# A change to a kernel

A Trainium2 kernel in Tile. Each change is traced through the code before it is run; then its result is given, and at the end why.

## The inputs

The reference program's inputs, by name, type and shape:

~~~text
x: float32 [12500, 128]
src: int32 [212500]
dst: int32 [212500]
edge_weight: float32 [212500]
L0_gnn_W1: float32 [128, 64]
L0_gnn_a_src1: float32 [64]
L0_gnn_a_dst1: float32 [64]
L0_gnn_b1: float32 [64]
L0_gnn_W2: float32 [64, 128]
L0_gnn_a_src2: float32 [128]
L0_gnn_a_dst2: float32 [128]
L0_gnn_b2: float32 [128]
L1_gnn_Wq: float32 [128, 128]
L1_gnn_bq: float32 [128]
L1_gnn_Wk: float32 [128, 128]
L1_gnn_bk: float32 [128]
L1_gnn_Wv: float32 [128, 128]
L1_gnn_bv: float32 [128]
L1_gnn_Wskip: float32 [128, 128]
L1_gnn_bskip: float32 [128]
L1_gnn_Wo: float32 [128, 128]
L1_gnn_bo: float32 [128]
L1_gnn_g1: float32 [128]
L1_gnn_b1: float32 [128]
L1_gnn_Wf1: float32 [128, 512]
L1_gnn_bf1: float32 [512]
L1_gnn_Wf2: float32 [512, 128]
L1_gnn_bf2: float32 [128]
L1_gnn_g2: float32 [128]
L1_gnn_b2: float32 [128]
L2_gnn_Wm: float32 [257, 128]
L2_gnn_bm: float32 [128]
L2_gnn_W1: float32 [256, 128]
L2_gnn_b1: float32 [128]
L2_gnn_W2: float32 [128, 128]
L2_gnn_b2: float32 [128]
~~~

## The kernel

This version passes the check below. Parts that the changes do not touch are left out, as marked.

~~~python
from contextlib import ExitStack
import concourse.bass as bass
import concourse.tile as tile
from concourse import mybir
from concourse.bass import ds
from concourse.masks import make_identity
from concourse._compat import with_exitstack
F32 = mybir.dt.float32
I32 = mybir.dt.int32
BF16 = mybir.dt.bfloat16
F8 = mybir.dt.float8e4
AF = mybir.ActivationFunctionType
ALU = mybir.AluOpType
AX = mybir.AxisListType
SPQ = mybir.EngineType.SP
ACTQ = mybir.EngineType.Activation
N = 12500
E = 212500
P = 128
T = (N + P - 1) // P
NP = T * P
LAST = N - (T - 1) * P
D = 128
HID = 64
H = 8
HD = D // H
FF = 512
CH = (E + P - 1) // P
U = 17
GS = 3
NG = (U + GS - 1) // GS
WB, WF = 3, 3
VW = U + WB + WF
EW = VW * P
RC = (CH + P - 1) // P
CP = RC * P
assert U * T >= CH
K = 16
SP_ = 125
SF = E // SP_
W = 340
NB = E // W
EP = max((U * (T - 1) + U + WF) * P + 1, CP * P)
D3 = 3 * D + 2
GT = 7
XW = D + H
HV = HD + 1
BIG = 1.0e30
FAR = 255.0
LN_EPS = 1e-5
SM_EPS = 1e-16
@with_exitstack
def gnn_kernel(ctx, tc, a, out):
    nc = tc.nc
    V, S, GP, PE, SY = nc.vector, nc.scalar, nc.gpsimd, nc.tensor, nc.sync
    PSUM = bass.MemoryType.PSUM
# ... lines 57 to 63 stand in the diff
    firsts_d = dram.tile([NB, 1], F32, name="firsts_d")
    list_d = dram.tile([T, 1], I32, name="list_d")
    gen_d = dram.tile([NP, XW], F32, name="gen_d")
    nf_d = dram.tile([5, P], BF16, name="nf_d")
    ww_d = dram.tile([3, D], BF16, name="ww_d")
    feat_d = dram.tile([T, 5, EW], BF16, name="feat_d")
    last_d = dram.tile([T, 5, EW], BF16, name="last_d")
    ewf_d = dram.tile([3, CP * P], BF16, name="ewf_d")
    first_d = dram.tile([1, (CP + 16) * P], BF16, name="first_d")
    xd = dram.tile([NP, D], F32, name="xd")
    x2d = dram.tile([NP, 2 * D], F32, name="x2d")
    st_d = dram.tile([T, P, VW * P], F8, name="st_d")
    se_d = dram.tile([T, P, VW * P], F8, name="se_d")
    t1 = dram.tile([NP, HID + 2], F32, name="t1")
# ... lines 78 to 82 left out
    ident = const.tile([P, P], F32, name="ident")
# ... lines 84 to 88 left out
    eps = const.tile([P, 1], F32, name="eps")
    V.memset(eps, LN_EPS)
    jslot_i = const.tile([P, K], I32, name="jslot_i")
    GP.iota(jslot_i, pattern=[[1, K]], base=0, channel_multiplier=0)
    jslot = const.tile([P, K], F32, name="jslot")
    V.tensor_copy(jslot, jslot_i)
    nid_i = const.tile([P, T], I32, name="nid_i")
    GP.iota(nid_i, pattern=[[P, T]], base=0, channel_multiplier=1)
    nid = const.tile([P, T], F32, name="nid")
    V.tensor_copy(nid, nid_i)
    AD = const.tile([P, T], F32, name="AD")
    MX = const.tile([P, T], F32, name="MX")
    RS = const.tile([P, T], F32, name="RS")
    NM = const.tile([P, T], F32, name="NM")
    IDX = const.tile([P, CP], I32, name="IDX")
    FIRST = const.tile([P, CP], BF16, name="FIRST")
    ADX = const.tile([P, T, 3, 2], BF16, name="ADX")
    FLAG = const.tile([P, T], I32, name="FLAG")
    LIST = const.tile([1, T], I32, name="LIST")
    NOV = const.tile([1, 1], I32, name="NOV")
    NCH = const.tile([1, T], I32, name="NCH")
    ROWG = const.tile([P, T], F32, name="ROWG")
    DEGG = const.tile([P, T], F32, name="DEGG")
# ... lines 112 to 117 stand in the diff
        di = ep.tile([SP_, SF], I32, name="di")
        ni = ep.tile([SP_, SF], I32, name="ni")
        si = ep.tile([SP_, SF], I32, name="si")
        SY.dma_start(di, flat(a["dst"]))
        SY.dma_start(si, flat(a["src"]))
        V.memset(ni[:, SF - 1:SF], N)
        SY.dma_start(ni[0:SP_ - 1, :],
                     a["dst"][1:1 + (SP_ - 1) * SF].rearrange("(p f) -> p f", f=SF))
        SY.dma_start(ni[SP_ - 1:SP_, 0:SF - 1],
                     a["dst"][(SP_ - 1) * SF + 1:E].rearrange("(p f) -> p f", p=1))
        df = ep.tile([SP_, SF], F32, name="df")
# ... lines 129 to 140 left out
        GP.iota(pad_i, pattern=[[1, EP - E]], base=4 * NP, channel_multiplier=0)
        pad2 = ep.tile([1, EP - E], F32, name="pad2")
        V.tensor_copy(pad2, pad_i)
        SY.dma_start(tail(dst_e), pad2)
        falls = ep.tile([SP_, SF], F32, name="falls")
        V.tensor_tensor(falls, ni, di, ALU.is_lt)
        nf = ep.tile([SP_, 1], F32, name="nf")
        V.tensor_reduce(nf, falls, AX.X, ALU.max)
        pf = psum([P, P], "mm", "pf")
        PE.matmul(pf[:1, :1], nf, ones[:SP_, :1], start=True, stop=True)
        unsorted = ep.tile([1, 1], I32, name="unsorted")
        V.tensor_copy(unsorted, pf[:1, :1])
# ... lines 153 to 273 stand in the diff
                        accum_out=nblk)
        blk = pool.tile([n, 1], F32, name=name + "bk")
        V.tensor_scalar(blk, nblk, -1.0, 0.0, op0=ALU.add, op1=ALU.max)
        blk_i = pool.tile([n, 1], I32, name=name + "bi")
        V.tensor_copy(blk_i, blk)
        db = pool.tile([n, W], F32, name=name + "db")
        GP.indirect_dma_start(out=db, out_offset=None, in_=blocks,
                              in_offset=bass.IndirectOffsetOnAxis(ap=blk_i[:, 0:1], axis=0))
        j2 = pool.tile([n, W], F32, name=name + "j2")
        within = pool.tile([n, 1], F32, name=name + "wi")
        V.tensor_scalar(j2, db, target, None, op0=ALU.is_lt, op1=ALU.add, accum_out=within)
# ... lines 285 to 418 stand in the diff
            V.tensor_copy(DEGG[:, ds(t, 1)], dg)
            pt = psum([P, P], "mm", "pt")
            PE.transpose(pt[:1, :], dg, ident)
            mxd = pp.tile([1, 1], F32, name="mxd")
            V.reduce_max(mxd, pt[:1, :], AX.X)
            mxi = pp.tile([1, 1], I32, name="mxi")
# ... lines 425 to 431 stand in the diff
    def norm(src, rs, nm):
        st = w_([P, V.BN_STATS_DIM], "st")
        V.bn_stats(st, src)
        mv = w_([P, V.BN_AGGR_DIM], "mv")
        V.bn_aggr(mv, st)
        yield
        S.activation(rs, mv[:, 1:2], AF.Sqrt, bias=eps)
        yield
        V.reciprocal(rs, rs)
        V.tensor_scalar(nm, mv[:, 0:1], rs, -1.0, op0=ALU.mult, op1=ALU.mult)
# ... lines 442 to 444 left out
        S.activation(h, x, AF.Relu, bias=NM[:, t:t + 1], scale=RS[:, t:t + 1])
        return h
    def pre(t, x):
        yield from norm(x, RS[:, t:t + 1], NM[:, t:t + 1])
        h = act_norm(t, x)
        yield
        return h
    def features(src, t, c=D):
# ... lines 453 to 459 left out
    def transposed(src, cols=D):
        pt = psum([P, 512], "mm", "pt")
        PE.transpose(pt[:cols, :P], src, ident)
        yield
        o = w_([P, P], "tp", bufs=4)
        S.copy(o[:cols, :], pt[:cols, :P])
        yield
        return o[:cols, :]
# ... lines 468 to 476 left out
    def rows(t):
        return slice(t * P, (t + 1) * P)
    def gat_begin(t, hT, wx, c, table):
        pm = psum([P, 512], "mm", "pm")
        PE.matmul(pm[:, :c + 2], hT, wx, start=True, stop=True)
        yield
        r = w_([P, D + 2], "gr")
        S.copy(r[:, :c], pm[:, :c])
        V.memset(r[:, c:c + 1], 1.0)
        V.tensor_copy(r[:, c + 1:c + 2], pm[:, c:c + 1])
        SY.dma_start(table[rows(t), :], r[:, :c + 2])
        am = w_([P, 2], "am")
        V.tensor_copy(am[:, 0:1], pm[:, c + 1:c + 2])
        e0 = w_([P, 1], "e0")
        V.tensor_add(e0, r[:, c + 1:c + 2], am[:, 0:1])
        V.scalar_tensor_tensor(am[:, 1:2], e0, 0.2, e0, op0=ALU.mult, op1=ALU.max)
        V.tensor_copy(AD[:, t:t + 1], am[:, 0:1])
        V.tensor_copy(MX[:, t:t + 1], am[:, 1:2])
        rest = w_([P, 2], "amr")
        V.tensor_copy(ADX[:, t, 0, :], am)
        V.tensor_tensor(rest, am, ADX[:, t, 0, :], ALU.subtract)
        V.tensor_copy(ADX[:, t, 1, :], rest)
        V.tensor_tensor(ADX[:, t, 2, :], rest, ADX[:, t, 1, :], ALU.subtract)
    def gat_end(r, c, bias):
        z = w_([P, 1], "z")
        V.tensor_scalar_add(z, r[:, c:c + 1], SM_EPS)
        V.reciprocal(z, z)
# ... lines 504 to 534 stand in the diff
        S.activation(o, o, AF.Relu)
        yield
        oT = yield from transposed(o, HID)
        yield from gat_begin(t, oT, w2x, D, t2)
    def after_gat2(t, r, x):
        o = gat_end(r, D, b02)
        xx = w_([P, 2 * D], "xx")
        V.tensor_add(xx[:, :D], x, o)
        V.tensor_add(xx[:, D:], xx[:, :D], bn2)
        SY.dma_start(x2d[rows(t), :], xx)
        yield
        hT = yield from transposed((yield from pre(t, xx[:, :D])))
        pm = psum([P, 512], "mm", "pm")
# ... lines 548 to 551 left out
        q, rest = pm[:, :D], w_([P, D], "rest")
# ... lines 553 to 576 left out
        pt = psum([P, 512], "mm", "pt")
# ... lines 578 to 580 left out
        hT = w_([P, 2 * P], "ha")
# ... lines 582 to 588 left out
        rs, nm = w_([P, 1], "rs"), w_([P, 1], "nm_")
        yield from norm(po, rs, nm)
        y = w_([P, D], "y")
        S.activation(y, po, AF.Identity, bias=nm, scale=rs)
        yield
        pt = psum([P, 512], "mm", "pt")
# ... lines 595 to 607 left out
        p2 = psum([P, 512], "mm", "p2")[:, :D]
        PE.matmul(p2, yT, ident, start=True, stop=False)
# ... lines 610 to 616 left out
        S.activation(u, p2, AF.Identity, bias=nm2, scale=rs2)
# ... lines 618 to 621 left out
        hT = yield from transposed((yield from pre(t, u)))
        pm = psum([P, 512], "mm", "pm")
# ... lines 624 to 630 left out
        hT = yield from transposed(act_norm(t, x))
        pm = psum([P, 512], "mm", "pm")
# ... lines 633 to 674 left out
    def listed(table, c, begin, chunk, wid, ew=False, dt=F32):
        with tc.tile_pool(name="loop", bufs=1) as lp, tc.tile_pool(name="edge", bufs=1) as ed:
# ... lines 677 to 814 left out
        acc, ew, ed = st["acc"][:, :D], st["ew"], st["ed"]
        for j in range(K):
            V.scalar_tensor_tensor(g[:, j, :], st["ww"], ew[:, j:j + 1], g[:, j, :],
                                   op0=ALU.mult, op1=ALU.add)
# ... lines 819 to 837 left out
                     saturate=False)
    def per_node(f, c, n):
        pm = by4("pm", "pm_st")
        PE.matmul(pm[:, :n, :].rearrange("p j e -> p (j e)"), NF, f[:, c * P:(c + n) * P],
                  start=True, stop=True)
        return pm
    def per_edge(f, c, n):
        pm = by4("pm", "pm_se")
        for j in range(n):
            PE.matmul(pm[:, j, :], f[:, (c + j) * P:(c + j + 1) * P], NF, start=True, stop=True)
# ... lines 848 to 853 stand in the diff
        banks = {}
        source, width = None, D
        made = True
        def __init__(self):
            self.rhs, self.gs, self.f, self.fa, self.x, self.n0 = {}, {}, {}, {}, {}, {}
            self.st, self.se = {}, {}
        def load(self, u):
            yield
        def load2(self, u):
            yield
# ... lines 864 to 932 left out
        def ends(self, t, post):
# ... lines 934 to 939 left out
            yield from post(t, r, self.x.pop(t, None))
        def listed_too(self, t, r):
            w = self.wids
            V.copy_predicated(r[:, :w], FLAG[:, t:t + 1].to_broadcast([P, w]), self.gt[:, :w])
        def summed(self, acc, w):
            pool = self.pool
            r3 = pool.tile([P, 2, XW], F32, name="r3")
            S.copy(r3[:, :, :w], acc[:, w:3 * w].rearrange("p (i c) -> p i c", i=2))
            yield
            r = pool.tile([P, XW], F32, name="r")
# ... lines 950 to 956 stand in the diff
                tc.tile_pool(name="ps_" + name, bufs=1, space=PSUM) as pp, tc.manual_schedule():
            ps_now, w.pool, w.table, w.wid, w.dt, w.wids = (pp, w.banks), pool, table, wid, dt, wids
            cal = {}
            def at(r, rank, g):
                cal.setdefault(r, []).append((rank, g))
            for u in range(T):
                r0 = u * RU
                at(r0 - RU, 0, w.load(u))
                at(r0 + RU - 4, 0, w.load2(u))
                for i, _ in enumerate(groups_of(u)):
                    at(r0 - RU + i * RG, 0, w.gather(u, i))
                    at(r0 + i * RG, 5, w.e1(u, i))
                    if w.e2_at is not None:
                        at(r0 + w.e2_at[i], 4, w.e2(u, i))
                if w.chain_at is not None:
                    at(r0 + w.chain_at, 3, w.chain(u))
                n = len(w.batches(u))
                rt = r0 + w.tile_at
                at(rt - RU, 0, w.tile_load(u))
                at(rt, 0, w.x_load(u))
# ... lines 977 to 982 stand in the diff
                live.sort(key=lambda g: g[0])
                live = [g for g in live if next(g[1], live) is not live]
                r += 1
    def nodes_of(pool, u):
        f = pool.tile([5, EW], BF16, name="fe", bufs=2)
        SY.dma_start(f[:, :U * P], feat_d[u, :, WB * P:(WB + U) * P])
        if u > 0:
            SY.dma_start(f[:, U * P:(U + WF) * P], feat_d[u - 1, :, (WB + U) * P:])
        if u + 1 < T:
            SY.dma_start(f[:, (U + WF) * P:], feat_d[u + 1, :, :WB * P])
        return f
    def spread(u, f, sts, c, n, each):
# ... lines 995 to 997 left out
        lo = max(c, U - WB)
        if u + 1 < T and lo < c + n:
            todo.append((u + 1, lo, U + WF + lo - (U - WB), c + n - lo))
        pm = {}
        lag = 0 if f is None else 2
        for i in range(len(todo) + lag):
            if i >= lag:
                t, c0, at, m = todo[i - lag]
# ... lines 1006 to 1008 left out
            if lag and 1 <= i <= len(todo):
                _, _, at, m = todo[i - 1]
# ... lines 1011 to 1068 left out
        pb = pb[:, :k * r].rearrange("p (s r) -> p s r", s=k)
# ... lines 1070 to 1089 left out
        def load(self, u):
            if self.made:
                self.f[u] = None
                self.st[u] = self.node_hots(u)
            else:
                self.f[u] = nodes_of(self.pool, u)
            yield
# ... lines 1097 to 1120 left out
                am = self.am[u] = pool.tile([P, U, 2], F32, name="am", bufs=3)
# ... lines 1122 to 1146 left out
            lo = self.lo[u] = pool.tile([P, U, 2], F32, name="lo")
# ... lines 1148 to 1181 left out
        bufs, source, width = 17, x2d, 2 * D
# ... lines 1183 to 1190 left out
        def load(self, u):
            self.st[u] = self.node_hots(u)
            for t in (u, u + 1):
                if t < T and t not in self.q:
                    self.q[t] = self.pool.tile([P, 3 * D], BF16, name="q", bufs=5)
                    SY.dma_start(self.q[t], tq[rows(t), :])
            yield
# ... lines 1198 to 1252 left out
    class maximum(Pass):
        feats, bufs, source, made, keep = last_d, 14, xd, False, False
# ... lines 1255 to 1259 left out
        def load(self, u):
            pool = self.pool
            e0, n = u * U * P, chunks_of(u) * P
            w = self.w[u] = pool.tile([9, U * P], BF16, name="w", bufs=3)
            for i in range(3):
                SY.dma_start(w[3 * i:3 * i + 3, :n], ewf_d[:, e0:e0 + n])
            n0 = self.n0[u] = pool.tile([P, U * P], BF16, name="n0", bufs=3)
            SY.dma_start(n0[:, :n], first_d[0, P + e0:P + e0 + n].partition_broadcast(P))
            yield
        def e1(self, u, i):
# ... lines 1270 to 1285 left out
            pt = by4("x", "pt_f")
# ... lines 1287 to 1299 left out
            return r
    class total(maximum):
        bufs, made = 24, True
        tile_at = 10
        banks = {"acc": 2, "mm": 2}
        def load(self, u):
            yield
        def e1(self, u, i):
            c0, m = groups_of(u)[i]
            for j in range(m):
# ... lines 1310 to 1316 stand in the diff
    edge_pass("attn", tkv, D + XW, F32, XW, attn(), after_attn)
    with tc.tile_pool(name="wwp", bufs=1) as wp:
        ww = wp.tile([P, D], F32, name="ww")
        SY.dma_start(ww, a["L2_gnn_Wm"][2 * D, :].partition_broadcast(P))
        def with_ww(g, mk, ng, st):
            st["ww"] = ww
            max_chunk(g, mk, ng, st)
        plain_listed(ts_, 3 * D, -BIG, True, with_ww)
    edge_pass("max", ts_, 3 * D, BF16, D + 1, maximum(), after_max)
    plain_listed(th, D3, 0.0, False, sum_chunk)
    edge_pass("sum", th, D3, BF16, D + 1, total(), after_sum)
def sort_edges(tc, a, dram, psum, ident, tri, src_e, ew_e, dst_e):
    nc = tc.nc
    V, S, G, PE, SY = nc.vector, nc.scalar, nc.gpsimd, nc.tensor, nc.sync
    B = SP_
# ... lines 1332 to 1334 left out
    def at(ix):
        return bass.IndirectOffsetOnAxis(ap=ix[:, 0:1], axis=0)
    def col(ap, e, n):
        return ap[ds(e, n)].rearrange("(p o) -> p o", o=1)
    with tc.tile_pool(name="sort", bufs=1) as sp:
        low = sp.tile([B, B], F32, name="low")
        V.memset(low, 1.0)
        G.affine_select(out=low, in_=low, compare_op=ALU.is_gt, fill=0.0, base=0,
                        pattern=[[-1, B]], channel_multiplier=1)
# ... lines 1344 to 1353 left out
            same = sp.tile([B, B], F32, name="same")
# ... lines 1355 to 1360 left out
            c0 = sp.tile([B, 1], F32, name="c0")
# ... lines 1362 to 1372 left out
        cnt = sp.tile([P, T], F32, name="cnt")
        SY.dma_start(cnt, cnt_d.rearrange("(p t) o -> p (t o)", p=P))
        run = sp.tile([P, T], F32, name="run")
        V.tensor_tensor_scan(run, cnt, zero, 0.0, op0=ALU.add, op1=ALU.add)
        pt = psum([P, P], "mm", "pt")
# ... lines 1378 to 1383 left out
        V.tensor_tensor_scan(runs, tots, zrow, 0.0, op0=ALU.add, op1=ALU.add)
        V.tensor_sub(runs, runs, tots)
        pb = psum([P, P], "mm", "pb")
        PE.transpose(pb[:, :1], runs, ident[:1, :1])
        base = sp.tile([P, 1], F32, name="base")
        V.tensor_copy(base, pb[:, :1])
        V.tensor_sub(run, run, cnt)
        V.tensor_scalar(run, run, base, None, op0=ALU.add)
# ... lines 1392 to 1437 left out
~~~

## The check

Each version is built for the chip and then run in the instruction-level simulator with its race detector on. The run must end, and the outputs must be finite and agree with the reference within bounds. A version can fail by a data race, a semaphore race, a deadlock, NaN or inf, wrong values, a read of memory that it has not written, or a refusal by the build. The simulator fills memory that was never written with NaN and refuses most reads of bytes that still belong to an earlier tile. Tile gives a tile its slot at its first write; tiles of one tag take their slots in the order in which the code first writes them, while other ready work may be reordered; a deadlock over slots is found when the kernel is built.

## Change 1, to the kernel above

~~~diff
--- before.py
+++ after.py
@@ -57,7 +57,7 @@
     dram = ctx.enter_context(tc.tile_pool(name="dram", bufs=1, space=bass.MemoryType.DRAM))
     const = ctx.enter_context(tc.tile_pool(name="const", bufs=1))
     psp = tc.tile_pool(name="ps", bufs=2, space=PSUM)
-    ps_now = psp.__enter__(), {"mm": 2, "b": 3}
+    ps_now = psp.__enter__(), {"mm": 2, "b": 2, "t": 2, "h": 2}
     src_e = dram.tile([EP, 1], F32, name="src_e")
     ew_e = dram.tile([EP, 1], F32, name="ew_e")
     dst_e = dram.tile([EP, 1], F32, name="dst_e")
@@ -112,6 +112,65 @@
     def psum(shape, tag, name):
         pool, banks = ps_now
         return pool.tile(shape, F32, tag=tag, name=name, bufs=banks[tag])
+    def load(name, shape, src):
+        w = const.tile(shape, F32, name="w_" + name)
+        S.dma_start(w, src)
+        return w
+    def mat(name):
+        return load(name, list(a[name].shape), a[name])
+    def line(ap):
+        return ap.rearrange("(o n) -> o n", o=1)
+    def col(name):
+        return load(name, [P, 1], a[name].rearrange("(p o) -> p o", o=1))
+    def row(name):
+        n = a[name].shape[0]
+        return load(name, [P, n], a[name].partition_broadcast(P))
+    w1x = const.tile([P, HID + 2], F32, name="w1x")
+    w2x = const.tile([HID, D + 2], F32, name="w2x")
+    avs = {}
+    for wx, cols, n in ((w1x, HID, "1"), (w2x, D, "2")):
+        S.dma_start(wx[:, :cols], a["L0_gnn_W" + n])
+        avs[n] = const.tile([cols, 2], F32, name="av" + n)
+        for i, c in enumerate(("src", "dst")):
+            S.dma_start(avs[n][:, i:i + 1],
+                        a[f"L0_gnn_a_{c}{n}"].rearrange("(p o) -> p o", o=1))
+    xpool = tc.tile_pool(name="xin", bufs=1)
+    xp = xpool.__enter__()
+    xs_in = []
+    for t0 in range(0, T, GT):
+        x = xp.tile([P, GT, D], F32, name=f"x{t0}")
+        n = min(GT, T - 1 - t0)
+        S.dma_start(x[:, :n, :],
+                    a["x"][t0 * P:(t0 + n) * P, :].rearrange("(t p) c -> p t c", p=P))
+        if n < GT:
+            V.memset(x[:, n, :], 0.0)
+            S.dma_start(x[:LAST, n, :], a["x"][(T - 1) * P:N, :])
+        xs_in.append(x)
+    wqkv = const.tile([P, 3 * D], F32, name="wqkv")
+    bqkv = const.tile([1, 3 * D], F32, name="bqkv")
+    for i, c in enumerate("qkv"):
+        S.dma_start(wqkv[:, i * D:(i + 1) * D], a["L1_gnn_W" + c])
+        S.dma_start(bqkv[:, i * D:(i + 1) * D], line(a["L1_gnn_b" + c]))
+    b01, b02 = row("L0_gnn_b1"), row("L0_gnn_b2")
+    wskip, wo = mat("L1_gnn_Wskip"), mat("L1_gnn_Wo")
+    wf1 = mat("L1_gnn_Wf1")
+    wf2 = load("wf2", [P, FF // P, D], a["L1_gnn_Wf2"].rearrange("(k p) c -> p k c", p=P))
+    bskip = col("L1_gnn_bskip")
+    bf1 = load("bf1", [P, FF // P], a["L1_gnn_bf1"].rearrange("(k p) -> p k", p=P))
+    bo = load("bo", [1, D], line(a["L1_gnn_bo"]))
+    bf2 = load("bf2", [1, D], line(a["L1_gnn_bf2"]))
+    g1, bn1, g2, bn2 = col("L1_gnn_g1"), col("L1_gnn_b1"), row("L1_gnn_g2"), row("L1_gnn_b2")
+    wres = const.tile([P, D], F32, name="wres")
+    bres = const.tile([1, D], F32, name="bres")
+    wd = load("wd", [P, D], a["L2_gnn_Wm"][0:D, :])
+    ws = load("ws", [P, D], a["L2_gnn_Wm"][D:2 * D, :])
+    bm = row("L2_gnn_bm")
+    wa = load("wa", [P, D], a["L2_gnn_W1"][0:D, :])
+    wb = load("wb", [P, D], a["L2_gnn_W1"][D:2 * D, :])
+    bh = load("bh", [P, 1], a["L2_gnn_b1"].rearrange("(p o) -> p o", o=1))
+    wu, bu = mat("L2_gnn_W2"), row("L2_gnn_b2")
+    wwr = const.tile([1, D], F32, name="wwr")
+    S.dma_start(wwr, a["L2_gnn_Wm"][2 * D:2 * D + 1, :])
     with tc.tile_pool(name="edges", bufs=1) as ep:
         flat = lambda ap: ap.rearrange("(p f) -> p f", p=SP_)
         dflat = lambda t: t[0:E, :].rearrange("(p f) o -> p (f o)", p=SP_)
@@ -153,121 +212,28 @@
         r_unsorted = nc.values_load(unsorted[0:1, 0:1], min_val=0, max_val=SP_)
     with tc.If(r_unsorted > 0):
         sort_edges(tc, a, dram, psum, ident, None, src_e, ew_e, dst_e)
-    def load(name, shape, src):
-        w = const.tile(shape, F32, name="w_" + name)
-        SY.dma_start(w, src)
-        return w
-    def mat(name):
-        return load(name, list(a[name].shape), a[name])
-    def line(ap):
-        return ap.rearrange("(o n) -> o n", o=1)
-    def col(name):
-        return load(name, [P, 1], a[name].rearrange("(p o) -> p o", o=1))
-    def row(name):
-        n = a[name].shape[0]
-        return load(name, [P, n], a[name].partition_broadcast(P))
-    w1x = const.tile([P, HID + 2], F32, name="w1x")
-    w2x = const.tile([HID, D + 2], F32, name="w2x")
-    SY.dma_start(w1x[:, :HID], a["L0_gnn_W1"])
-    SY.dma_start(w2x[:, :D], a["L0_gnn_W2"])
-    wqkv = const.tile([P, 3 * D], F32, name="wqkv")
-    bqkv = const.tile([1, 3 * D], F32, name="bqkv")
-    for i, c in enumerate("qkv"):
-        SY.dma_start(wqkv[:, i * D:(i + 1) * D], a["L1_gnn_W" + c])
-        SY.dma_start(bqkv[:, i * D:(i + 1) * D], line(a["L1_gnn_b" + c]))
-    S.mul(wqkv[:, :D], wqkv[:, :D], float(HD) ** -0.5)
-    S.mul(bqkv[:, :D], bqkv[:, :D], float(HD) ** -0.5)
-    b01, b02 = row("L0_gnn_b1"), row("L0_gnn_b2")
-    wskip, wo = mat("L1_gnn_Wskip"), mat("L1_gnn_Wo")
-    wf1 = mat("L1_gnn_Wf1")
-    wf2 = load("wf2", [P, FF // P, D], a["L1_gnn_Wf2"].rearrange("(k p) c -> p k c", p=P))
-    bskip = col("L1_gnn_bskip")
-    bf1 = load("bf1", [P, FF // P], a["L1_gnn_bf1"].rearrange("(k p) -> p k", p=P))
-    bo = load("bo", [1, D], line(a["L1_gnn_bo"]))
-    bf2 = load("bf2", [1, D], line(a["L1_gnn_bf2"]))
-    g1, bn1, g2, bn2 = col("L1_gnn_g1"), col("L1_gnn_b1"), row("L1_gnn_g2"), row("L1_gnn_b2")
-    wres = const.tile([P, D], F32, name="wres")
-    bres = const.tile([1, D], F32, name="bres")
-    wd = load("wd", [P, D], a["L2_gnn_Wm"][0:D, :])
-    ws = load("ws", [P, D], a["L2_gnn_Wm"][D:2 * D, :])
-    bm = row("L2_gnn_bm")
-    wa = load("wa", [P, D], a["L2_gnn_W1"][0:D, :])
-    wb = load("wb", [P, D], a["L2_gnn_W1"][D:2 * D, :])
-    bh = load("bh", [P, 1], a["L2_gnn_b1"].rearrange("(p o) -> p o", o=1))
-    wu, bu = mat("L2_gnn_W2"), row("L2_gnn_b2")
-    with tc.tile_pool(name="fold", bufs=1) as fp:
-        pt = psum([P, P], "mm", "pt")
-        PE.transpose(pt, wskip, ident)
-        wt = fp.tile([P, D], F32, name="wst")
-        V.tensor_copy(wt, pt)
-        pv = psum([P, P], "mm", "pv")
-        PE.matmul(pv, wt, wo, start=True, stop=True)
-        V.tensor_add(wres, pv, ident)
-        pv = psum([P, P], "mm", "pv")
-        PE.matmul(pv[:1, :], bskip, wo, start=True, stop=True)
-        V.tensor_add(bres, pv[:1, :], bo)
-        for wx, rows_, cols, n in ((w1x, P, HID, "1"), (w2x, HID, D, "2")):
-            av = fp.tile([cols, 2], F32, name="av" + n)
-            SY.dma_start(av[:, 0:1], a["L0_gnn_a_src" + n].rearrange("(p o) -> p o", o=1))
-            SY.dma_start(av[:, 1:2], a["L0_gnn_a_dst" + n].rearrange("(p o) -> p o", o=1))
-            pt = psum([P, P], "mm", "pt")
-            PE.transpose(pt[:cols, :rows_], wx[:, :cols], ident[:rows_, :rows_])
-            wt = fp.tile([cols, rows_], F32, name="wt" + n)
-            V.tensor_copy(wt, pt[:cols, :rows_])
-            pv = psum([P, P], "mm", "pv")
-            PE.matmul(pv[:rows_, :2], wt, av, start=True, stop=True)
-            V.tensor_copy(wx[:, cols:cols + 2], pv[:rows_, :2])
     def three(pool, x, shape, name):
-        parts, rest = [], x
+        parts = []
         for i in range(3):
             b = pool.tile(shape, BF16, name=f"{name}b{i}")
-            V.tensor_copy(b, rest)
+            S.copy(b, x)
             parts.append(b)
             if i < 2:
-                nxt = pool.tile(shape, F32, name=f"{name}r{i}")
-                V.tensor_tensor(nxt, rest, b, ALU.subtract)
-                rest = nxt
+                V.tensor_tensor(x, x, b, ALU.subtract)
         return parts
     def square(pool, x, shape, name):
-        i = pool.tile(shape, I32, name=name + "i")
+        i = x
         V.tensor_tensor(i, x, x, ALU.mult)
-        parts = []
-        for j, m in enumerate((0xFF00, 0xFF)):
-            k = pool.tile(shape, I32, name=f"{name}k", bufs=1)
-            V.tensor_scalar(k, i, m, None, op0=ALU.bitwise_and)
-            b = pool.tile(shape, BF16, name=f"{name}b{j}")
-            V.tensor_copy(b, k)
-            parts.append(b)
-        return parts
-    NF = const.tile([5, P], BF16, name="NF")
-    WW = const.tile([9, D], BF16, name="WW")
-    with tc.tile_pool(name="rows", bufs=1) as rp:
-        ni_ = rp.tile([1, P], I32, name="ni_")
-        GP.iota(ni_, pattern=[[1, P]], base=0, channel_multiplier=0)
-        n_ = rp.tile([1, P], F32, name="n_")
-        V.tensor_copy(n_, ni_)
-        hi, lo = square(rp, n_, [1, P], "n2")
-        m2 = rp.tile([1, P], BF16, name="m2")
-        V.tensor_scalar_mul(m2, n_, -2.0)
-        o1 = rp.tile([1, P], BF16, name="o1")
-        V.memset(o1, 1.0)
-        for k, x in enumerate((hi, lo, m2, o1, o1)):
-            SY.dma_start(nf_d[k:k + 1, :], x)
-        SY.dma_start(NF, nf_d)
-        wwr = rp.tile([1, D], F32, name="wwr")
-        SY.dma_start(wwr, a["L2_gnn_Wm"][2 * D:2 * D + 1, :])
-        for i, x in enumerate(three(rp, wwr, [1, D], "ww")):
-            SY.dma_start(ww_d[i:i + 1, :], x)
-        for i in range(3):
-            SY.dma_start(WW[3 * i:3 * i + 3, :],
-                         ww_d[i:i + 1, :].rearrange("o c -> (o c)").partition_broadcast(3))
-        z = rp.tile([P, 7 * XW], F32, name="zeros")
-        V.memset(z, 0.0)
-        gz = gen_d.rearrange("(p t) c -> p (t c)", p=P)
-        for k in range(T // 7):
-            SY.dma_start(gz[:, k * 7 * XW:(k + 1) * 7 * XW], z)
+        yield
+        hi = pool.tile(shape, BF16, name=name + "hi")
+        S.copy(hi, i)
+        yield
+        lo = pool.tile(shape, BF16, name=name + "lo")
+        V.tensor_tensor(lo, i, hi, ALU.subtract)
+        yield
+        return hi, lo
     blocks = dst_e[0:E, :].rearrange("(b w) o -> b (w o)", w=W)
-    def lower(pool, target, n, name):
+    def lower(pool, first, target, n, name):
         j1 = pool.tile([n, NB], F32, name=name + "j1")
         nblk = pool.tile([n, 1], F32, name=name + "nb")
         V.tensor_scalar(j1, first[:n, :], target, None, op0=ALU.is_lt, op1=ALU.add,
@@ -285,134 +251,259 @@
         r = pool.tile([n, 1], F32, name=name + "rw")
         V.scalar_tensor_tensor(r, blk, float(W), within, op0=ALU.mult, op1=ALU.add)
         return r
-    fpool = tc.tile_pool(name="firsts", bufs=1)
-    first = fpool.__enter__().tile([P, NB], F32, name="first")
-    with tc.tile_pool(name="csr", bufs=1) as cp:
-        db = cp.tile([SP_, SF], F32, name="db")
-        SY.dma_start(db, dst_e[0:E, :].rearrange("(p f) o -> p (f o)", p=SP_))
-        fb = cp.tile([SP_, SF // W], F32, name="fb")
-        V.tensor_copy(fb, db.rearrange("p (b w) -> p b w", w=W)[:, :, 0])
-        SY.dma_start(firsts_d.rearrange("(p b) o -> p (b o)", p=SP_), fb)
-        SY.dma_start(first, firsts_d.rearrange("b o -> (b o)").partition_broadcast(P))
-        T1 = T + 1
-        tn_i = cp.tile([P, 1], I32, name="tn_i")
+    NF = const.tile([5, P], BF16, name="NF")
+    WW = const.tile([9, D], BF16, name="WW")
+    def chunks(out, x, on):
+        o = out.rearrange("p (r b) -> p r b", b=RC)
+        for b0 in range(0, RC, 4):
+            n = min(4, RC - b0)
+            px = psum([P, 4, P], "b", "px")
+            for b in range(n):
+                PE.transpose(px[:, b, :], x[:, (b0 + b) * P:(b0 + b + 1) * P], ident)
+            yield
+            on(o[:, :, b0:b0 + n].rearrange("p r b -> p b r"), px[:, :n, :])
+    def small_rows(rp):
+        ni_ = rp.tile([1, P], I32, name="ni_")
+        GP.iota(ni_, pattern=[[1, P]], base=0, channel_multiplier=0)
+        n_ = rp.tile([1, P], F32, name="n_")
+        V.tensor_copy(n_, ni_)
+        m2 = rp.tile([1, P], BF16, name="m2")
+        V.tensor_scalar_mul(m2, n_, -2.0)
+        hi, lo = yield from square(rp, n_, [1, P], "n2")
+        o1 = rp.tile([1, P], BF16, name="o1")
+        V.memset(o1, 1.0)
+        for k, x in enumerate((hi, lo, m2, o1, o1)):
+            SY.dma_start(nf_d[k:k + 1, :], x)
+        SY.dma_start(NF, nf_d)
+        for i, x in enumerate(three(rp, wwr, [1, D], "ww")):
+            SY.dma_start(ww_d[i:i + 1, :], x)
+        for i in range(3):
+            SY.dma_start(WW[3 * i:3 * i + 3, :],
+                         ww_d[i:i + 1, :].rearrange("o c -> (o c)").partition_broadcast(3))
+    def prepared(wp):
+        flat = lambda d: d[0:CP * P, :].rearrange("(p f) o -> p (f o)", p=P)
+        rd_ = wp.tile([T, EW + 2], F32, name="raw_d")
+        V.memset(rd_[0:1, :WB * P + 1], -1.0)
+        SY.dma_start(rd_[0:1, WB * P + 1:],
+                     dst_e[0:EW + 1 - WB * P, :].rearrange("(p f) o -> p (f o)", p=1))
+        at1 = dst_e[(U - WB) * P - 1:(U - WB) * P, :]
+        SY.dma_start(rd_[1:, :], bass.AP(at1.tensor, at1.offset, [[U * P, T - 1], [1, EW + 2]]))
+        sd = wp.tile([P, RC * P], F32, name="sd")
+        SY.dma_start(sd, flat(src_e))
+        dd = wp.tile([P, RC * P + 1], F32, name="dd")
+        V.memset(dd[0:1, 0:1], -1.0)
+        SY.dma_start(dd[0:1, 1:], dst_e[0:RC * P, :].rearrange("(p f) o -> p (f o)", p=1))
+        before = dst_e[RC * P - 1:RC * P, :]
+        SY.dma_start(dd[1:, :], bass.AP(before.tensor, before.offset,
+                                        [[RC * P, P - 1], [1, RC * P + 1]]))
+        ed_ = wp.tile([P, RC * P], F32, name="ed_")
+        SY.dma_start(ed_, flat(ew_e))
+        zb = wp.tile([1, 15 * P], BF16, name="zb")
+        V.memset(zb, 0.0)
+        SY.dma_start(first_d[:, 0:P], zb[:, :P])
+        SY.dma_start(first_d[:, (CP + 1) * P:], zb)
+        z = wp.tile([P, 7 * XW], F32, name="zeros")
+        GP.memset(z, 0.0)
+        gz = gen_d.rearrange("(p t) c -> p (t c)", p=P)
+        for k in range(T // 7):
+            SY.dma_start(gz[:, k * 7 * XW:(k + 1) * 7 * XW], z)
+        tn_i = wp.tile([P, 1], I32, name="tn_i")
         GP.iota(tn_i, pattern=[[0, 1]], base=0, channel_multiplier=P)
-        tn = cp.tile([P, 1], F32, name="tn")
+        tid = wp.tile([T, 1], I32, name="tid")
+        GP.iota(tid, pattern=[[0, 1]], base=0, channel_multiplier=1)
+        none = wp.tile([1, T], I32, name="none")
+        GP.memset(none, 0)
+        SY.dma_start(list_d.rearrange("(p t) c -> p (t c)", p=1), none)
+        o1 = wp.tile([T, EW], BF16, name="o1")
+        GP.memset(o1, 1.0)
+        for k in (0, 1):
+            SY.dma_start(feat_d[:, k, :], o1)
+        yield
+        tn = wp.tile([P, 1], F32, name="tn")
         V.tensor_copy(tn, tn_i)
-        rowc = lower(cp, tn[:T1, :], T1, "lt")
-        p1 = psum([P, P], "mm", "p1")
-        PE.transpose(p1[:1, :T1], rowc, ident[:T1, :T1])
-        rowr = cp.tile([1, T1], F32, name="rowr")
-        V.tensor_copy(rowr, p1[:1, :T1])
-        with tc.tile_pool(name="csr_e", bufs=1) as wp:
-            def chunks(out, x):
-                o = out.rearrange("p (r b) -> p r b", b=RC)
-                for b0 in range(0, RC, 4):
-                    n = min(4, RC - b0)
-                    px = psum([P, 4, P], "b", "px")
-                    for b in range(n):
-                        PE.transpose(px[:, b, :], x[:, (b0 + b) * P:(b0 + b + 1) * P], ident)
-                    V.tensor_copy(o[:, :, b0:b0 + n].rearrange("p r b -> p b r"), px[:, :n, :])
-            flat = lambda d: d[0:CP * P, :].rearrange("(p f) o -> p (f o)", p=P)
-            sd = wp.tile([P, RC * P], F32, name="sd")
-            SY.dma_start(sd, flat(src_e))
-            dd = wp.tile([P, RC * P + 1], F32, name="dd")
-            V.memset(dd[0:1, 0:1], -1.0)
-            SY.dma_start(dd[0:1, 1:], dst_e[0:RC * P, :].rearrange("(p f) o -> p (f o)", p=1))
-            before = dst_e[RC * P - 1:RC * P, :]
-            SY.dma_start(dd[1:, :], bass.AP(before.tensor, before.offset,
-                                            [[RC * P, P - 1], [1, RC * P + 1]]))
-            ed_ = wp.tile([P, RC * P], F32, name="ed_")
-            SY.dma_start(ed_, flat(ew_e))
-            chunks(IDX, sd)
-            ch = wp.tile([P, RC * P], F32, name="ch")
-            V.tensor_tensor(ch, dd[:, 1:], dd[:, :RC * P], ALU.not_equal)
-            chunks(FIRST, ch)
-            m = wp.tile([P, RC * P], BF16, name="m")
-            V.tensor_scalar_mul(m, ch, -BIG)
-            SY.dma_start(first_d[0, P:(CP + 1) * P].rearrange("(p f) -> p f", p=P), m)
-            zb = wp.tile([1, 15 * P], BF16, name="zb")
-            V.memset(zb, 0.0)
-            SY.dma_start(first_d[:, 0:P], zb[:, :P])
-            SY.dma_start(first_d[:, (CP + 1) * P:], zb)
-            for i, x in enumerate(three(wp, ed_, [P, RC * P], "ew")):
-                SY.dma_start(ewf_d[i].rearrange("(p f) -> p f", p=P), x)
-        long_ = cp.tile([T, 1], F32, name="long_")
-        cnt = cp.tile([T, 1], F32, name="cnt")
-        tn1 = cp.tile([P, 1], F32, name="tn1")
+        tn1 = wp.tile([P, 1], F32, name="tn1")
         V.tensor_scalar_mul(tn1, tn, -1.0)
-        with tc.tile_pool(name="csr_d", bufs=1) as dp:
-            rd_ = dp.tile([T, EW + 1], F32, name="raw_d")
-            V.memset(rd_[0:1, :WB * P], -1.0)
-            SY.dma_start(rd_[0:1, WB * P:],
-                         dst_e[0:EW + 1 - WB * P, :].rearrange("(p f) o -> p (f o)", p=1))
-            at1 = dst_e[(U - WB) * P:(U - WB) * P + 1, :]
-            SY.dma_start(rd_[1:, :], bass.AP(at1.tensor, at1.offset, [[U * P, T - 1], [1, EW + 1]]))
-            o1 = dp.tile([T, EW], BF16, name="o1")
-            V.tensor_tensor(o1[:, P:], rd_[:, P:EW], rd_[:, :EW - P], ALU.is_equal)
-            V.memset(o1[0:1, :(WB + 1) * P], 0.0)
-            V.tensor_reduce(long_, o1[:, P:], AX.X, ALU.max)
-            lst = dp.tile([T, EW], F32, name="lst")
-            V.tensor_tensor(lst, rd_[:, 1:], rd_[:, :EW], ALU.not_equal)
-            dl = dp.tile([T, EW], F32, name="dl")
-            V.tensor_scalar(dl, rd_[:, :EW], tn1[:T, :], FAR, op0=ALU.add, op1=ALU.min)
-            V.tensor_scalar_max(dl, dl, -1.0)
-            below = dp.tile([T, 1], F32, name="below")
-            V.tensor_scalar(o1, dl, -0.5, None, op0=ALU.is_lt, op1=ALU.add, accum_out=below)
-            V.tensor_scalar(o1, dl, P - 0.5, None, op0=ALU.is_lt, op1=ALU.add, accum_out=cnt)
-            V.tensor_sub(cnt, cnt, below)
-            V.memset(o1, 1.0)
-            for o in (feat_d, last_d):
-                hi, lo = square(dp, dl, [T, EW], "q")
-                xb = dp.tile([T, EW], BF16, name="xb")
-                V.tensor_copy(xb, dl)
-                for k, y in enumerate((o1, o1, xb, hi, lo)):
-                    SY.dma_start(o[:, k, :], y)
-                if o is feat_d:
-                    V.scalar_tensor_tensor(dl, dl, -FAR, lst, op0=ALU.add, op1=ALU.mult)
-                    V.tensor_scalar_add(dl, dl, FAR)
+        tn2 = wp.tile([P, 1], F32, name="tn2")
+        V.tensor_scalar_add(tn2, tn, float(P))
+        yield
+        w = rd_[:, 1:EW + 1]
+        eq = wp.tile([T, EW], BF16, name="eq")
+        V.tensor_tensor(eq[:, P:], w[:, P:], w[:, :EW - P], ALU.is_equal)
+        V.memset(eq[0:1, :(WB + 1) * P], 0.0)
+        yield
+        long_ = wp.tile([T, 1], F32, name="long_")
+        V.tensor_reduce(long_, eq[:, P:], AX.X, ALU.max)
+        yield
+        f = wp.tile([T, 2], F32, name="f")
+        V.tensor_scalar(f[:, 0:1], rd_[:, 0:1], tn[:T, :], long_, op0=ALU.is_ge, op1=ALU.max)
+        V.tensor_scalar(f[:, 1:2], rd_[:, EW + 1:], tn2[:T, :], f[:, 0:1], op0=ALU.is_lt,
+                        op1=ALU.max)
+        yield
         p2 = psum([P, P], "mm", "p2")
-        PE.transpose(p2[:1, :T], long_, ident[:T, :T])
-        flag = cp.tile([1, T], F32, name="flag")
-        V.tensor_tensor(flag, rowr[:, 1:T1], rowr[:, 0:T], ALU.subtract)
-        p4 = psum([P, P], "mm", "p4")
-        PE.transpose(p4[:1, :T], cnt, ident[:T, :T])
-        V.tensor_tensor(flag, flag, p4[:1, :T], ALU.not_equal)
-        V.tensor_tensor(flag, flag, p2[:1, :T], ALU.max)
+        PE.transpose(p2[:1, :T], f[:, 1:2], ident[:T, :T])
+        yield
+        flag = wp.tile([1, T], F32, name="flag")
+        V.tensor_copy(flag, p2[:1, :T])
+        zr = wp.tile([1, T], F32, name="zr")
+        V.memset(zr, 0.0)
+        ord_ = wp.tile([1, T], F32, name="ord_")
+        V.tensor_tensor_scan(ord_, flag, zr, 0.0, op0=ALU.add, op1=ALU.add)
+        V.tensor_copy(NOV, ord_[:, T - 1:T])
+        at = wp.tile([1, T], F32, name="at")
+        V.scalar_tensor_tensor(at, flag, -float(2 * T), ord_, op0=ALU.mult, op1=ALU.add)
+        V.tensor_scalar_add(at, at, float(2 * T - 1))
+        yield
         pfl = psum([P, P], "mm", "pfl")
         PE.matmul(pfl[:, :T], ones[0:1, :], flag, start=True, stop=True)
-        V.tensor_copy(FLAG, pfl[:, :T])
-        zr = cp.tile([1, T], F32, name="zr")
-        V.memset(zr, 0.0)
-        ord_ = cp.tile([1, T], F32, name="ord_")
-        V.tensor_tensor_scan(ord_, flag, zr, 0.0, op0=ALU.add, op1=ALU.add)
-        V.tensor_copy(NOV, ord_[:, T - 1:T])
-        at = cp.tile([1, T], F32, name="at")
-        V.scalar_tensor_tensor(at, flag, -float(2 * T), ord_, op0=ALU.mult, op1=ALU.add)
-        V.tensor_scalar_add(at, at, float(2 * T - 1))
         p3 = psum([P, P], "mm", "p3")
         PE.transpose(p3[:T, 0:1], at, ident[0:1, 0:1])
-        at_i = cp.tile([T, 1], I32, name="at_i")
+        yield
+        V.tensor_copy(FLAG, pfl[:, :T])
+        at_i = wp.tile([T, 1], I32, name="at_i")
         V.tensor_copy(at_i, p3[:T, 0:1])
-        tid = cp.tile([T, 1], I32, name="tid")
-        GP.iota(tid, pattern=[[0, 1]], base=0, channel_multiplier=1)
-        none = cp.tile([1, T], I32, name="none")
-        V.memset(none, 0)
-        SY.dma_start(list_d.rearrange("(p t) c -> p (t c)", p=1), none)
         GP.indirect_dma_start(out=list_d, in_=tid, in_offset=None,
                               out_offset=bass.IndirectOffsetOnAxis(ap=at_i[:, 0:1], axis=0),
                               bounds_check=T - 1, oob_is_err=False)
         SY.dma_start(LIST, list_d.rearrange("(p t) c -> p (t c)", p=1))
+        yield
+        yield from chunks(IDX, sd, V.tensor_copy)
+        ch = wp.tile([P, RC * P], F32, name="ch")
+        V.tensor_tensor(ch, dd[:, 1:], dd[:, :RC * P], ALU.not_equal)
+        yield
+        yield from chunks(FIRST, ch, S.copy)
+        m = wp.tile([P, RC * P], BF16, name="m")
+        S.mul(m, ch, -BIG)
+        SY.dma_start(first_d[0, P:(CP + 1) * P].rearrange("(p f) -> p f", p=P), m)
+        yield
+        dl = w
+        V.tensor_scalar(dl, w, tn1[:T, :], FAR, op0=ALU.add, op1=ALU.min)
+        V.tensor_scalar_max(dl, dl, -1.0)
+        yield
+        xb = wp.tile([T, EW], BF16, name="xb")
+        S.copy(xb, dl)
+        SY.dma_start(feat_d[:, 2, :], xb)
+        hi, lo = yield from square(wp, dl, [T, EW], "q")
+        for k, y in ((3, hi), (4, lo)):
+            SY.dma_start(feat_d[:, k, :], y)
+        yield
+        for i, x in enumerate(three(wp, ed_, [P, RC * P], "ew")):
+            SY.dma_start(ewf_d[i].rearrange("(p f) -> p f", p=P), x)
+            yield
+    AM = const.tile([P, T, 2], F32, name="AM")
+    def before_gat1(dp, t0, x):
+        at = slice(t0, t0 + GT)
+        st = dp.tile([P, GT, V.BN_STATS_DIM], F32, name="st")
+        for j in range(GT):
+            V.bn_stats(st[:, j, :], x[:, j, :])
+        yield
+        mv = dp.tile([P, GT, V.BN_AGGR_DIM], F32, name="mv")
+        for j in range(GT):
+            V.bn_aggr(mv[:, j, :], st[:, j, :])
+        yield
+        rs = RS[:, at]
+        S.activation(rs, mv[:, :, 1], AF.Sqrt, bias=eps)
+        yield
+        V.reciprocal(rs, rs)
+        V.scalar_tensor_tensor(NM[:, at], mv[:, :, 0], -1.0, rs, op0=ALU.mult, op1=ALU.mult)
+        yield
+        pm = psum([P, 512], "h", "pm")[:, :GT * (HID + 2)].rearrange("p (t c) -> p t c", t=GT)
+        for j0, n in ((0, 4), (4, GT - 4)):
+            h = dp.tile([P, 4, D], F32, name="h")
+            for j in range(n):
+                t = t0 + j0 + j
+                S.activation(h[:, j, :], x[:, j0 + j, :], AF.Relu, bias=NM[:, t:t + 1],
+                             scale=RS[:, t:t + 1])
+            yield
+            pt = psum([P, 4, P], "t", "pt")
+            for j in range(n):
+                PE.transpose(pt[:, j, :], h[:, j, :], ident)
+            yield
+            hT = dp.tile([P, 4, P], F32, name="hT")
+            (V.tensor_copy if j0 else S.copy)(hT[:, :n, :], pt[:, :n, :])
+            yield
+            for j in range(n):
+                PE.matmul(pm[:, j0 + j, :], hT[:, j, :], w1x, start=True, stop=True)
+            yield
+        r = dp.tile([P, GT, HID + 2], F32, name="r")
+        V.memset(r[:, :, HID:HID + 1], 1.0)
+        S.copy(r[:, :, :HID], pm[:, :, :HID])
+        V.tensor_copy(AM[:, at, :], pm[:, :, HID:])
+        yield
+        V.tensor_copy(r[:, :, HID + 1:], AM[:, at, 0:1])
+        SY.dma_start(t1[t0 * P:(t0 + GT) * P, :].rearrange("(t p) c -> p t c", p=P), r)
+        yield
+    def logits_of_loops(dp):
+        V.tensor_copy(AD, AM[:, :, 1])
+        e0 = dp.tile([P, T], F32, name="e0")
+        V.tensor_add(e0, AM[:, :, 0], AD)
+        V.scalar_tensor_tensor(MX, e0, 0.2, e0, op0=ALU.mult, op1=ALU.max)
+        am = dp.tile([P, T, 2], F32, name="am")
+        V.tensor_copy(am[:, :, 0], AD)
+        V.tensor_copy(am[:, :, 1], MX)
+        for i in range(3):
+            V.tensor_copy(ADX[:, :, i, :], am)
+            if i < 2:
+                V.tensor_tensor(am, am, ADX[:, :, i, :], ALU.subtract)
+    def run(gens, every, also=None, start=0):
+        gens, live, more, turn = iter(gens), [], True, 0
+        while more or live or also is not None:
+            if more and turn % every == 0:
+                g = next(gens, None)
+                more = g is not None
+                if more:
+                    live.append(g)
+            live = [g for g in live if next(g, live) is not live]
+            if also is not None and turn >= start and next(also, live) is live:
+                also = None
+            turn += 1
+    with tc.manual_schedule(), tc.tile_pool(name="prepared", bufs=1) as wp, \
+            tc.tile_pool(name="before", bufs=3) as dp:
+        late = prepared(wp)
+        next(late)
+        S.mul(wqkv[:, :D], wqkv[:, :D], float(HD) ** -0.5)
+        S.mul(bqkv[:, :D], bqkv[:, :D], float(HD) ** -0.5)
+        with tc.tile_pool(name="fold", bufs=1) as fp:
+            for wx, rows_, cols, n in ((w1x, P, HID, "1"), (w2x, HID, D, "2")):
+                pt = psum([P, P], "mm", "pt")
+                PE.transpose(pt[:cols, :rows_], wx[:, :cols], ident[:rows_, :rows_])
+                wt = fp.tile([cols, rows_], F32, name="wt" + n)
+                V.tensor_copy(wt, pt[:cols, :rows_])
+                pv = psum([P, P], "mm", "pv")
+                PE.matmul(pv[:rows_, :2], wt, avs[n], start=True, stop=True)
+                V.tensor_copy(wx[:, cols:cols + 2], pv[:rows_, :2])
+            pt = psum([P, P], "mm", "pt")
+            PE.transpose(pt, wskip, ident)
+            wt = fp.tile([P, D], F32, name="wst")
+            V.tensor_copy(wt, pt)
+            pv = psum([P, P], "mm", "pv")
+            PE.matmul(pv, wt, wo, start=True, stop=True)
+            V.tensor_add(wres, pv, ident)
+            pv = psum([P, P], "mm", "pv")
+            PE.matmul(pv[:1, :], bskip, wo, start=True, stop=True)
+            V.tensor_add(bres, pv[:1, :], bo)
+        def others():
+            yield from late
+            yield from small_rows(wp)
+        run((before_gat1(dp, i * GT, x) for i, x in enumerate(xs_in)), 5, others(), 6)
+        logits_of_loops(dp)
+    xpool.__exit__(None, None, None)
     with tc.tile_pool(name="prep", bufs=1) as pp:
         n_over = nc.values_load(NOV[0:1, 0:1], min_val=0, max_val=T)
         with tc.For_i(0, n_over) as i:
             t = nc.values_load(LIST[0:1, ds(i, 1)], min_val=0, max_val=T - 1)
+            db = pp.tile([SP_, SF], F32, name="db")
+            SY.dma_start(db, dst_e[0:E, :].rearrange("(p f) o -> p (f o)", p=SP_))
+            fb = pp.tile([SP_, SF // W], F32, name="fb")
+            V.tensor_copy(fb, db.rearrange("p (b w) -> p b w", w=W)[:, :, 0])
+            SY.dma_start(firsts_d.rearrange("(p b) o -> p (b o)", p=SP_), fb)
+            first = pp.tile([P, NB], F32, name="first")
+            SY.dma_start(first, firsts_d.rearrange("b o -> (b o)").partition_broadcast(P))
             tg = pp.tile([P, 1], F32, name="tg")
             V.tensor_copy(tg, nid[:, ds(t, 1)])
-            r0 = lower(pp, tg, P, "pa")
+            r0 = lower(pp, first, tg, P, "pa")
             tg1 = pp.tile([P, 1], F32, name="tg1")
             V.tensor_scalar_add(tg1, tg, 1.0)
-            r1 = lower(pp, tg1, P, "pb")
+            r1 = lower(pp, first, tg1, P, "pb")
             dg = pp.tile([P, 1], F32, name="dg")
             V.tensor_sub(dg, r1, r0)
             V.tensor_copy(ROWG[:, ds(t, 1)], r0)
@@ -425,7 +516,6 @@
             V.tensor_scalar_add(mxi, mxd, float(K - 1))
             V.tensor_scalar(NCH[0:1, ds(i, 1)], mxi, K.bit_length() - 1, None,
                             op0=ALU.arith_shift_right)
-    fpool.__exit__(None, None, None)
     work = ctx.enter_context(tc.tile_pool(name="work", bufs=2))
     def w_(shape, name, bufs=None):
         return work.tile(shape, F32, name=name, bufs=bufs)
@@ -504,31 +594,6 @@
         o = w_([P, D], "go")
         V.scalar_tensor_tensor(o[:, :c], r[:, :c], z, bias, op0=ALU.mult, op1=ALU.add)
         return o[:, :c]
-    def run(gens, width):
-        gens, live, more = iter(gens), [], True
-        while more or live:
-            while more and len(live) < width:
-                g = next(gens, None)
-                more = g is not None
-                if more:
-                    live.append(g)
-            live = [g for g in live if next(g, live) is not live]
-    def before_gat1(t, x):
-        hT = yield from transposed((yield from pre(t, x)))
-        yield from gat_begin(t, hT, w1x, HID, t1)
-    def before_gat1s():
-        with tc.tile_pool(name="xin", bufs=3) as xp:
-            for t0 in range(0, T, GT):
-                x = xp.tile([P, GT, D], F32, name="xg")
-                n = min(GT, T - 1 - t0)
-                SY.dma_start(x[:, :n, :],
-                             a["x"][t0 * P:(t0 + n) * P, :].rearrange("(t p) c -> p t c", p=P))
-                if n < GT:
-                    V.memset(x[:, n, :], 0.0)
-                    SY.dma_start(x[:LAST, n, :], a["x"][(T - 1) * P:N, :])
-                for j in range(GT):
-                    yield before_gat1(t0 + j, x[:, j, :])
-    run(before_gat1s(), 2)
     psp.__exit__(None, None, None)
     def after_gat1(t, r, x):
         o = gat_end(r, HID, b01)
@@ -848,6 +913,48 @@
         return pm
     RG = 4
     RU = RG * NG
+    def last_rows(pool):
+        tn_i = pool.tile([T, 1], I32, name="tn_i", bufs=1)
+        V.tensor_scalar(tn_i, nid_i[:T, 0:1], -P, None, op0=ALU.mult)
+        tn1 = pool.tile([T, 1], F32, name="tn1", bufs=1)
+        V.tensor_copy(tn1, tn_i)
+        yield
+        n = 4 * P
+        o1 = pool.tile([T, n], BF16, name="lo1", bufs=1)
+        V.memset(o1, 1.0)
+        for c0 in range(0, EW, n):
+            n = min(n, EW - c0)
+            rd_ = pool.tile([T, 4 * P + 1], F32, name="lrd")
+            k = max(0, WB * P - c0)
+            if k:
+                V.memset(rd_[0:1, :k], -1.0)
+            if k < n + 1:
+                e0 = c0 + k - WB * P
+                SY.dma_start(rd_[0:1, k:n + 1],
+                             dst_e[e0:e0 + n + 1 - k, :].rearrange("(p f) o -> p (f o)", p=1))
+            at1 = dst_e[(U - WB) * P + c0:(U - WB) * P + c0 + 1, :]
+            SY.dma_start(rd_[1:, :n + 1],
+                         bass.AP(at1.tensor, at1.offset, [[U * P, T - 1], [1, n + 1]]))
+            for i in range(4):
+                yield
+            lst = pool.tile([T, 4 * P], F32, name="lst")[:, :n]
+            V.tensor_tensor(lst, rd_[:, 1:n + 1], rd_[:, :n], ALU.not_equal)
+            yield
+            dl = pool.tile([T, 4 * P], F32, name="ldl")[:, :n]
+            V.tensor_scalar(dl, rd_[:, :n], tn1, FAR, op0=ALU.add, op1=ALU.min)
+            yield
+            V.tensor_scalar(dl, dl, -1.0, -FAR, op0=ALU.max, op1=ALU.add)
+            yield
+            V.tensor_tensor(dl, dl, lst, ALU.mult)
+            yield
+            V.tensor_scalar_add(dl, dl, FAR)
+            yield
+            xb = pool.tile([T, 4 * P], BF16, name="lxb")[:, :n]
+            S.copy(xb, dl)
+            hi, lo = yield from square(pool, dl, [T, n], f"lq{n}")
+            for k, y in enumerate((o1[:, :n], o1[:, :n], xb, hi, lo)):
+                SY.dma_start(last_d[:, k, c0:c0 + n], y)
+            yield
     class Pass:
         feats, bufs = feat_d, 18
         chain_at, e2_at, tile_at = None, None, None
@@ -950,7 +1057,7 @@
             V.tensor_add(r[:, :w], acc[:, :w], r3[:, 0, :w])
             V.tensor_add(r[:, :w], r[:, :w], r3[:, 1, :w])
             return r
-    def edge_pass(name, table, wid, dt, wids, work_of, post):
+    def edge_pass(name, table, wid, dt, wids, work_of, post, extra=()):
         nonlocal ps_now
         w = work_of
         with tc.tile_pool(name=name, bufs=2) as pool, \
@@ -977,6 +1084,8 @@
                 for b in range(n):
                     at(rt + RU - 9 - 3 * (n - 1 - b), 2, w.batch(u, b, n))
                 at(rt + RU - 4, 1, w.ends(u, post))
+            for g in extra:
+                at(0, 1, g(pool))
             live, r = [], min(cal)
             while live or cal:
                 live += cal.pop(r, [])
@@ -1310,7 +1419,7 @@
                 self.rhs[u * U + c0 + j] = self.gs[u, i], j
             yield
     gat_listed(t1, HID)
-    edge_pass("gat1", t1, HID + 2, F32, HID + 1, gat(HID), after_gat1)
+    edge_pass("gat1", t1, HID + 2, F32, HID + 1, gat(HID), after_gat1, [last_rows])
     gat_listed(t2, D)
     edge_pass("gat2", t2, D + 2, F32, D + 1, gat(D, a["x"]), after_gat2)
     attn_listed()
~~~

### Trace

**Step 1. The hunks.**
- Line 57: the PSUM map becomes `{"mm": 2, "b": 2, "t": 2, "h": 2}`.
- Line 112: weight loads move ahead of the edges, onto `S.dma_start`. Pool `xin` holds 14 tiles, with new `avs` and const `wwr`.
- Line 153: `three` and `square` work in place. `lower` takes `first`. `prepared`, `small_rows`, `before_gat1`, `logits_of_loops` and `run` replace the fold, rows, csr and firsts blocks. `raw_d` gains a column and the flag has a new rule.
- Prep loop: `firsts_d` and `first` are built inside `For_i`.
- Line 504: the old `run` and `before_gat1s` go.
- Line 848: `last_rows` writes `last_d` in pieces.
- `edge_pass` gains `extra`, and gat1 passes `[last_rows]`.

**Step 2. PSUM.** 2+2+2+2 = 8 banks, exactly what the Trainium skill's PSUM page gives per partition. `[P, 4, P]` F32 is 2048 B, one bank. `pm` uses 7*66 = 462 columns, inside 512. The seven matmuls in that bank all have `start=True`. By that page a start clears bits, not data, and no group accumulates further, so columns already written survive. `psp` exits before the edge passes open their own PSUM pool.

**Step 3. Can the staggered generators lock on slots?** Segments of `before_gat1`: 5 writes h, 6 pt, 7 hT, 8 the first pm matmuls, 9 to 12 repeat, 13 evacuates pm, 14 stores r. A generator starts every 5 turns.
- Generator k holds pm from turn 5k+8 to 5k+13. k+1 takes the second slot at 5k+13, and k+2 needs one at 5k+18, after the release.
- Tag "t": k reads its second pt at turn 5k+11, and k+1 writes its first at the same turn but later in `live`.
- h, hT and r have 3 buffers and live one turn or a little more.
- In `prepared`, "mm" holds at most `pfl` and `p3`, while the fold's tiles are traced earlier. `px` is copied before the next is written.

No first write precedes, in code order, the release it needs.

**Step 4. A shared tag.** `prepared` makes `o1` [T, EW], and `small_rows(wp)` makes another `o1` [1, P], with bufs=1. The first is last read by the two `feat_d[:, k, :]` stores in the opening segment. The second is written after all of `late`. The slot is sized to the larger, so this is an ordinary reuse.

**Step 5. The window with one more column.** T=98, EW=2944, EP=1669*128+1=213633.
- Row 0: `V.memset(rd_[0:1, :WB * P + 1], -1.0)` fills 385 columns. The DMA fills 2946-385 = 2561, and its source length is 2944+1-384 = 2561.
- Row 1 starts at 1791. Row 97 starts at 1791+96*2176 = 210687 and ends at 213633 = EP, in bounds.
- Shifted view `w = rd_[:, 1:EW + 1]` starts row 1 at 1792, as the old one did.
- `eq[:, :P]` stays unwritten outside row 0, but the reduce reads `eq[:, P:]` only.

**Step 6. Does the flag still mark every overflowing tile?** `f[:, 0:1]` is set when the edge before the window is at least t*128, or a run exceeds 128. `f[:, 1:2]` adds the case where the edge after the window is below (t+1)*128. With sorted edges that is exactly a tile whose edges spill out. Row 0 sees -1 >= 0, false. Row 97 sees a pad value from base 4*NP, so false. Both pointer scalars are F32, so they share one dtype, as the Vector page requires.

**Step 7. In-place arithmetic.** In `square`, 255*255 = 65025 rounds in bf16 to 65024, remainder 1. In general the remainder is at most 128, an integer bf16 holds exactly, so hi+lo is exact. `S.copy(xb, dl)` and `m2` read their source before the square is traced, so Tile orders the overwrite after them. `three` subtracts each part in place, the same series as before. After `dl` overwrites `w`, nothing needs the raw values: `f` was computed earlier, and `last_rows` reloads from `dst_e`.

**Step 8. gat1 preparation.** The last x tile has t0=91 and n=6: memset of slot 6, then 84 rows by DMA into the same tile. `mv[:, :, 1]` gives [P, 7] against `rs` [P, 7]. The old table put pm[:, c] in column c+1 and took AD from pm[:, c+1]. The new code copies both to AM, uses AM[...,0] for r and AM[:, :, 1] for AD. ADX again gets am, am-ADX0, then the next remainder. The ScalarE and VectorE reads of one `pm` bank are a collision hazard by the PSUM page, but they are on one tile, where Tile's bank tracking serializes them.

**Step 9. Folding.** `avs["1"]` is [64, 2] and `avs["2"]` is [128, 2], both DMA-loaded. They match `wt` [cols, rows_] as operands. w1x's last two columns are written before the first `before_gat1` matmul.

**Step 10. `chunks`, `first_d`, rows.** `CP` = 13*128; b0 = 0, 4, 8, 12, the last with n=1. Output [P, n, 128] matches `px[:, :n, :]`. `first_d` is covered: 128 zeros, CP*P values, 15*128 zeros. `wwr` is loaded by DMA before `three` alters it.

**Step 11. `last_rows`.** c0 = 0, 512, ..., 2560, with final n=384.
- c0=0: k=384, the memset covers 384 columns, and the DMA fills 384:513 from `dst_e[0:129]`.
- c0=512: k=0, e0=128, 513 values.
- c0=2560: row 97 begins at 1792+208896+2560 = 213248 and takes 385 values, ending at 213633.

`nid_i[:T, 0:1]` is the partition number, and times -128 it is exact. max, -FAR, times lst, +FAR equals the old formula. For the tiles made in each piece, two buffers per tag rotate, each released within its piece. `last_d` is complete by gat1's end, since the loop runs `while live or cal`, and its first reader is the max pass.

**Step 12. The prep loop.** `db`, `fb`, `firsts_d` and `first` are written in that order in each trip before `lower` reads them. `"padb"` is another tag than `"db"`. With zero trips nothing reads them.

**Step 13. Space.** `prepared` is about 93.7 kB, `before` about 3*7.3 = 22 kB, `xin` 14*3584 = 50.2 kB, fold 1.3 kB, const about 37 kB. That makes near 204 kB against about 212,800 usable, about 9 kB to spare, with some const tiles unseen. Its other tiles are left out, so that total cannot be formed.

**Step 14. Weighing.** Every traced place closes. The riskiest new access is the in-place rewrite of `raw_d` beside the flag logic, closed by `f` being computed before `dl = w`, with the widened read ending exactly at EP. The residue of risk is SBUF space, in the new block and in gat1. The forecast is that the version passes.

Verdict before the run: it passes the check (chance of passing: 80 in 100).

### Result

The version passed the check. It also gave the right result on a Trainium2 chip.

## Why change 1 passed

A near version deadlocked:

~~~text
DeadlockException: Deadlock detected!
Tile pm_532 (needed by I-573, InstMatmult from kernel.py::425) is waiting for a slot of tag 'h' of pool 'ps' (bufs=2); all of that tag's slots are held by pm_520, pm_526.
If the tiles on a line above must be live at the same time, raise bufs= for their tag or give some of them another tag.
  line 1543, in kernel: with tile.TileContext(nc) as tc:
~~~

From that version to this one:

~~~diff
--- before.py
+++ after.py
@@ -445,8 +445,8 @@
             if i < 2:
                 V.tensor_tensor(am, am, ADX[:, :, i, :], ALU.subtract)
-    def run(gens, width, also=None, start=0):
+    def run(gens, every, also=None, start=0):
         gens, live, more, turn = iter(gens), [], True, 0
         while more or live or also is not None:
-            while more and len(live) < width:
+            if more and turn % every == 0:
                 g = next(gens, None)
                 more = g is not None
@@ -485,5 +485,5 @@
             yield from late
             yield from small_rows(wp)
-        run((before_gat1(dp, i * GT, x) for i, x in enumerate(xs_in)), 3, others(), 6)
+        run((before_gat1(dp, i * GT, x) for i, x in enumerate(xs_in)), 5, others(), 6)
         logits_of_loops(dp)
     xpool.__exit__(None, None, None)
~~~

The tight place is tag `h`. The map gives `"h": 2`, and each `before_gat1` fills one `pm` over two half-batches. Counting a generator's `next` calls from 1, its first write to `pm` is in segment 8 and its last reads, `S.copy(r[:, :, :HID], pm[:, :, :HID])` and the copy into `AM`, are in segment 13.

`if more and turn % every == 0:` with `every` 5 starts generators five turns apart. Generator k holds its slot from turn 5k+8 to 5k+13 (turns counted from 1), k+1 writes first at 5k+13, and k+2 only at 5k+18. At most two `pm` tiles are held, and k's slot is released by reads traced before k+2's first write.

The near version filled up to width 3 at once, so three generators reached segment 8 in the same turn. The third one's first matmul came in code order before any evacuation of the first two. The message says just that: `pm_532` waits for tag 'h' of pool 'ps' (bufs=2), held by `pm_520` and `pm_526`. The rule that a slot is taken at first write, in code order, comes from the check's text; the held slots come from the message. That the three ids are generators 0, 1 and 2 is likely, since the message does not name them.

The trace in hindsight. Step 3 decided it: its `pm` turns, 5k+8, 5k+13 and 5k+18, recount correctly and are the real protection.

Step 3 is also right on tag "t", where it says "k reads its second pt at turn 5k+11, and k+1 writes its first at the same turn". The second `pt` is written in segment 10, turn 5k+10, and read in segment 11; k+1 writes its first in segment 6, turn 5k+11. The quoted sentence stands.

Step 6 overstates one point: its two edge tests are not "exactly" the tiles that spill, since a tile with no edges is flagged too when the edge before its window is at or above t*128. Every tile that does spill is still flagged, so the verdict does not change. Step 14 ranked the `raw_d` rewrite above the `h` slots, where the near version broke. The result settles the space doubt of step 13, which rested on left-out tiles.

To carry over. When generators are interleaved over a PSUM tag with fixed `bufs` under `tc.manual_schedule()`, count turns from a tile's first write to its last read and check that no more generators than slots fall inside that span in code order.
